# Reworked prologue for weight quantisation: new staging slots, a different split of work between engines, and later scale rows

A Trainium2 kernel in raw Bass, reviewed for correctness before it was run.

## The reference

~~~python
import numpy as np
import jax
import jax.numpy as jnp
def _softmax(x, axis=-1):
    return jax.nn.softmax(x, axis=axis)
def _gelu(x):
    return jax.nn.gelu(x, approximate=True)
def _silu(x):
    return jax.nn.silu(x)
def _sigmoid(x):
    return jax.nn.sigmoid(x)
def _layernorm(x, axis=-1, eps=1e-05):
    m = jnp.mean(x, axis=axis, keepdims=True)
    v = jnp.var(x, axis=axis, keepdims=True)
    return (x - m) / jnp.sqrt(v + eps)
def _scatter_add(tgt, idx, src, axis=0):
    return tgt.at[idx].add(src)
def _segment_sum(src, seg, n):
    return jax.ops.segment_sum(src, seg, n)
kernel_name = 'mk_adaln_ffn_d1_seqx_r4_10e621'
def setup_inputs(seed: int=0):
    np.random.seed(seed)
    _w = jnp.asarray
    def _rec_inputs():
        import jax
        import jax.numpy as jnp
        _rk = jax.random.key(seed)
        x = -7.109e-05 + 0.9999 * jax.random.normal(jax.random.fold_in(_rk, 1), (8, 256, 1024), jnp.float32)
        _lenS = 256 - jax.random.randint(jax.random.fold_in(_rk, 7), (8,), 0, max(1, 256 // 4) + 1, jnp.int32)
        _lenS2 = 256 - jax.random.randint(jax.random.fold_in(_rk, 8), (8,), 0, max(1, 256 // 4) + 1, jnp.int32)
        itok_B_1_14 = jax.random.randint(jax.random.fold_in(_rk, 11), (8,), 1, 15, jnp.int32)
        return (x, itok_B_1_14)
    x, itok_B_1_14 = _rec_inputs()
    def _L0_cond_setup():
        import jax, jax.numpy as jnp
        import numpy as np
        B, S, D_IN = (8, 512, 1024)
        A, D_OUT = (16, 1024)
        key = jax.random.key(seed)
        k1, k2, k3 = jax.random.split(key, 3)
        x = jax.random.normal(k1, (B, S, D_IN), dtype=jnp.float32)
        weight = jax.random.normal(k2, (A, D_OUT, D_IN), dtype=jnp.float32) * 0.02
        adapter_ids = jax.random.randint(k3, (B,), 0, A, dtype=jnp.int64)
        return {'x': x, 'weight': weight, 'adapter_ids': adapter_ids}
    _L0_cond_all = _L0_cond_setup()
    _L0_cond_in = {k: v for k, v in _L0_cond_all.items() if k in ('weight',)}
    del _L0_cond_all
    def _L0_ffn_setup():
        import jax, jax.numpy as jnp
        import numpy as np
        EPS = 1e-05
        QMAX = 127.0
        def _fake_quant_lastdim(x):
            s = jnp.max(jnp.abs(x), axis=-1, keepdims=True) / QMAX
            s = jnp.maximum(s, 1e-08)
            q = jnp.clip(jnp.round(x / s), -QMAX, QMAX) * s
            return q
        def _dyn_quant_linear(x, w, b):
            xq = _fake_quant_lastdim(x)
            wq = _fake_quant_lastdim(w)
            return jnp.einsum('bti,oi->bto', xq, wq) + b
        def _layernorm(x, gamma, beta):
            mu = jnp.mean(x, axis=-1, keepdims=True)
            var = jnp.mean(jnp.square(x - mu), axis=-1, keepdims=True)
            return (x - mu) * jax.lax.rsqrt(var + EPS) * gamma + beta
        key = jax.random.key(seed)
        k1, k2, k3, k4, k5 = jax.random.split(key, 5)
        B, T, INTER, LLM = (8, 64, 1024, 1024)
        return {'vit_embeds': jax.random.normal(k1, (B, T, INTER), jnp.float32), 'gamma': jnp.ones((INTER,), jnp.float32), 'beta': jnp.zeros((INTER,), jnp.float32), 'w1': jax.random.normal(k2, (LLM, INTER), jnp.float32) * 0.02, 'b1': jax.random.normal(k3, (LLM,), jnp.float32) * 0.02, 'w3': jax.random.normal(k4, (LLM, LLM), jnp.float32) * 0.02, 'b3': jax.random.normal(k5, (LLM,), jnp.float32) * 0.02}
    _L0_ffn_all = _L0_ffn_setup()
    _L0_ffn_in = {k: v for k, v in _L0_ffn_all.items() if k in ('gamma', 'beta', 'w1', 'b1', 'w3', 'b3')}
    del _L0_ffn_all
    return {'x': x, 'itok_B_1_14': itok_B_1_14, 'L0_cond_weight': _L0_cond_in['weight'], 'L0_ffn_gamma': _L0_ffn_in['gamma'], 'L0_ffn_beta': _L0_ffn_in['beta'], 'L0_ffn_w1': _L0_ffn_in['w1'], 'L0_ffn_b1': _L0_ffn_in['b1'], 'L0_ffn_w3': _L0_ffn_in['w3'], 'L0_ffn_b3': _L0_ffn_in['b3']}
def reference(x, itok_B_1_14, L0_cond_weight, L0_ffn_gamma, L0_ffn_beta, L0_ffn_w1, L0_ffn_b1, L0_ffn_w3, L0_ffn_b3):
    import jax
    import jax.numpy as jnp
    def _L0_cond_ref(x, weight, adapter_ids):
        import jax, jax.numpy as jnp
        import numpy as np
        B, S, D_IN = (8, 512, 1024)
        A, D_OUT = (16, 1024)
        w = weight[adapter_ids]
        return jnp.einsum('bij,bkj->bik', x, w)
    def _L0_ffn_ref(vit_embeds, gamma, beta, w1, b1, w3, b3):
        import jax, jax.numpy as jnp
        import numpy as np
        EPS = 1e-05
        QMAX = 127.0
        def _fake_quant_lastdim(x):
            s = jnp.max(jnp.abs(x), axis=-1, keepdims=True) / QMAX
            s = jnp.maximum(s, 1e-08)
            q = jnp.clip(jnp.round(x / s), -QMAX, QMAX) * s
            return q
        def _dyn_quant_linear(x, w, b):
            xq = _fake_quant_lastdim(x)
            wq = _fake_quant_lastdim(w)
            return jnp.einsum('bti,oi->bto', xq, wq) + b
        def _layernorm(x, gamma, beta):
            mu = jnp.mean(x, axis=-1, keepdims=True)
            var = jnp.mean(jnp.square(x - mu), axis=-1, keepdims=True)
            return (x - mu) * jax.lax.rsqrt(var + EPS) * gamma + beta
        h = _layernorm(vit_embeds, gamma, beta)
        h = _dyn_quant_linear(h, w1, b1)
        h = jax.nn.gelu(h, approximate=False)
        h = _dyn_quant_linear(h, w3, b3)
        return h
    x = x + _L0_ffn_ref(_L0_cond_ref(x, L0_cond_weight, itok_B_1_14), L0_ffn_gamma, L0_ffn_beta, L0_ffn_w1, L0_ffn_b1, L0_ffn_w3, L0_ffn_b3)
    return x
_drawn_inputs = setup_inputs
def setup_inputs(seed=0):
    import zlib
    import numpy as np
    out = dict(_drawn_inputs(seed))
    spreads = {'L0_ffn_gamma': (1.0, 0.2), 'L0_ffn_beta': (0.0, 0.31)}
    factors = {'L0_ffn_b1': 6.731, 'L0_ffn_b3': 2.972}
    for name, (base, spread) in spreads.items():
        noise = np.random.default_rng([zlib.crc32(name.encode()), seed]).standard_normal(out[name].shape)
        drawn = base * np.exp(spread * noise) if base else spread * noise
        out[name] = jnp.asarray(drawn.astype(out[name].dtype))
    for name, factor in factors.items():
        out[name] = (out[name] * factor).astype(out[name].dtype)
    return out
~~~

## The kernel before

This version passed the check below.

~~~python
from contextlib import ExitStack
import concourse.bass as bass
from concourse import mybir
F32 = mybir.dt.float32
F32R = mybir.dt.float32r
BF16 = mybir.dt.bfloat16
I16 = mybir.dt.int16
I32 = mybir.dt.int32
ALU = mybir.AluOpType
ACT = mybir.ActivationFunctionType
AX_X = mybir.AxisListType.X
P = 128
BLK = 32
BANK = 512
EPS = 1e-5
QMAX = 127.0
SMIN = 1e-8
MAGIC = 12582912.0
def adaln_ffn_kernel(nc, x, ids, weight, gamma, beta, w1, b1, w3, b3, out):
    B, S, D = x.shape
    N_ADAPTERS = weight.shape[0]
    TT = S // P
    KH = D // BANK
    CH = 2
    UNITS = KH * CH
    CB = D // P
    CU = CB // CH
    NQ = P // BLK
    JX = D // NQ
    JQ = JX // CH
    KB = BANK // BLK
    RT = D // P
    PREP = 2 * RT
    PREP_SLOTS = 4
    GROUPS = PREP // PREP_SLOTS
    VECTOR_GROUP = GROUPS - 1
    assert (TT, KH, UNITS) == (2, 2, 4) and CB * S == CU * BANK
    with ExitStack() as ctx:
        def sb(name, shape, dtype):
            return ctx.enter_context(nc.sbuf_tensor(name, shape, dtype))
        def psum(name, shape):
            return ctx.enter_context(nc.psum_tensor(name, shape, F32))
        def sem(name):
            return ctx.enter_context(nc.semaphore(name))
        w_nat = sb("w_nat", [P, 2, KB, JQ], F32)
        w_t = sb("w_t", [P, 2, CU, BANK], F32)
        w_hi = sb("w_hi", [P, UNITS, CU, BANK], F32R)
        w_lo = sb("w_lo", [P, UNITS, CU, BANK], F32R)
        x_hi = sb("x_hi", [P, CB, S], F32R)
        x_lo = sb("x_lo", [P, CB, S], F32R)
        x_res = sb("x_res", [P, TT, D], F32)
        y = sb("y", [P, TT, D], F32)
        a = sb("a", [P, TT, D], F32)
        o = sb("o", [P, TT, D], F32)
        q_t = sb("q_t", [P, TT, CB, P], BF16)
        w_q = [sb(f"w{n}_q", [P, CB, D], BF16) for n in (1, 3)]
        w_scale_row = sb("w_scale_row", [P, 2, D], F32)
        rows = sb("rows", [P, 4, D], F32)
        gamma_row, beta_row, b1_row, b3_row = (rows[:, k] for k in range(4))
        ident = sb("ident", [P, P], F32)
        ident_16 = sb("ident_16", [P, P], BF16)
        ones = sb("ones", [P, P], F32)
        magic = sb("magic", [P, 1], F32)
        minus_half = sb("minus_half", [P, TT], F32)
        minus_one = sb("minus_one", [P, TT], F32)
        eps = sb("eps", [P, TT], F32)
        act_warm = sb("act_warm", [P, 1], F32)
        ids_sb = sb("ids_sb", [1, B], I32)
        stats = sb("stats", [P, TT, KH, 6], F32)
        mean_var = sb("mean_var", [P, TT, 2], F32)
        var_eps = sb("var_eps", [P, TT], F32)
        minus_mean = sb("minus_mean", [P, TT], F32)
        rstd = sb("rstd", [P, TT], F32)
        shift = sb("shift", [P, TT], F32)
        h_max, h_scale, h_inv = (sb(n, [P, TT], F32) for n in ("h_max", "h_scale", "h_inv"))
        g_max, g_scale, g_inv = (sb(n, [P, TT], F32) for n in ("g_max", "g_scale", "g_inv"))
        wq_max, wq_scale, wq_inv = (sb(n, [P, PREP], F32) for n in ("wq_max", "wq_scale", "wq_inv"))
        w3_slots = w_q[1][:].rearrange("p c n -> p (c n)").bitcast(F32).rearrange("p (k n) -> p k n", n=D)
        a_slots, x_slots, o_slots = ([buf[:, k, :] for k in range(TT)] for buf in (a, x_res, o))
        prep_slot = (a_slots + x_slots + [w3_slots[:, k] for k in range(PREP_SLOTS)]
                     + o_slots + a_slots + x_slots + o_slots)
        o_tiles = (8, 9)
        slot_tile_before = [-1] * 10 + [0, 1, 2, 3, 8, 9]
        rows_1 = [y[0:1, 0], y[0:1, 1], w_scale_row[0:1, 0], w_scale_row[0:1, 1]]
        diag = q_t[:].rearrange("p t c n -> p (t c n)").bitcast(F32)
        y_ps = psum("y_ps", [P, KH, TT, BANK])
        work_ps = psum("work_ps", [P, 4, BANK])
        work_pair = work_ps[:, 2:4, :]
        def transposed(n, dtype):
            return work_ps[:, n, :].bitcast(dtype).rearrange("p (c k) -> p c k", k=P)
        ids_loaded = sem("ids_loaded")
        rows_loaded = sem("rows_loaded")
        x_loaded = sem("x_loaded")
        x_res_loaded = sem("x_res_loaded")
        w_loaded = [sem(f"w_loaded{s}") for s in range(2)]
        prep_loaded = [sem(f"prep_loaded{s}") for s in range(PREP)]
        stored = [sem(f"stored{t}") for t in range(TT)]
        consts_zeroed = sem("consts_zeroed")
        consts_ready = sem("consts_ready")
        act_warmed = sem("act_warmed")
        w_transposed = sem("w_transposed")
        w_hi_ready = sem("w_hi_ready")
        w_lo_ready = sem("w_lo_ready")
        w_used = sem("w_used")
        x_transposed = sem("x_transposed")
        x_hi_ready = sem("x_hi_ready")
        x_lo_ready = sem("x_lo_ready")
        x_b3_ready = sem("x_b3_ready")
        y_done = sem("y_done")
        y_copied = sem("y_copied")
        y_stats = sem("y_stats")
        mean_var_ready = sem("mean_var_ready")
        var_eps_ready = sem("var_eps_ready")
        minus_mean_ready = sem("minus_mean_ready")
        rstd_ready = sem("rstd_ready")
        shift_ready = sem("shift_ready")
        normed = sem("normed")
        gamma_done = sem("gamma_done")
        h_ready = sem("h_ready")
        h_max_ready = sem("h_max_ready")
        h_scale_ready = sem("h_scale_ready")
        h_inv_ready = sem("h_inv_ready")
        h_rounded = sem("h_rounded")
        h_transposed = sem("h_transposed")
        h_t_ready = sem("h_t_ready")
        ffn1_done = sem("ffn1_done")
        ffn1_scaled = sem("ffn1_scaled")
        ffn1_biased = sem("ffn1_biased")
        g_ready = sem("g_ready")
        g_max_ready = sem("g_max_ready")
        g_scale_ready = sem("g_scale_ready")
        g_inv_ready = sem("g_inv_ready")
        g_rounded = sem("g_rounded")
        g_transposed = sem("g_transposed")
        g_t_ready = sem("g_t_ready")
        ffn2_done = sem("ffn2_done")
        ffn2_scaled = sem("ffn2_scaled")
        out_scaled = sem("out_scaled")
        out_ready = sem("out_ready")
        wq_max_ready = sem("wq_max_ready")
        wq_scale_ready = sem("wq_scale_ready")
        wq_inv_ready = sem("wq_inv_ready")
        wq_rounded = sem("wq_rounded")
        wq_transposed = sem("wq_transposed")
        wq_ready = sem("wq_ready")
        wq_ready_last = sem("wq_ready_last")
        rows_ready = sem("rows_ready")
        last_gamma_done = sem("last_gamma_done")
        last_scaled = sem("last_scaled")
        last_out_ready = sem("last_out_ready")
        diag_ready = sem("diag_ready")
        scale_row_done = sem("scale_row_done")
        scale_row_ready = sem("scale_row_ready")
        def is_first(b):
            return isinstance(b, int) and b == 0
        def wait_past(eng, semaphore, count):
            if not (isinstance(count, int) and count <= 0):
                eng.wait_ge(semaphore, count)
        x_nat = w_nat[:, 0].rearrange("p kb j -> p (kb j)").rearrange("p (sb j) -> p sb j", j=JX)
        x_nat_first = o[:].rearrange("p t (k j) -> p (t k) j", j=JX)
        x_t, x_t_first = (w_t[:, n].rearrange("p c k -> p (c k)").rearrange("p (c s) -> p c s", s=S)
                          for n in range(2))
        def wait_unit_used(eng, b, u):
            if u % CH == CH - 1:
                wait_past(eng, y_done, UNITS * b + u + 1)
            else:
                wait_past(eng, w_used, KH * b + u // CH + 1)
        block = ctx.enter_context(nc.Block())
        @block.sync
        def _(sp):
            def load_x(b):
                first = is_first(b)
                dst = x_nat_first if first else x_nat
                if not first:
                    sp.wait_ge(w_transposed, UNITS * b + 1)
                for q in range(NQ):
                    src = x[bass.ds(b, 1), :, q * JX:(q + 1) * JX]
                    sp.dma_start(dst[BLK * q:BLK * (q + 1)], src.rearrange("o (sb s) j -> s (o sb) j", s=BLK)
                                 ).then_inc(x_loaded, 16)
            def load_residual(b):
                if is_first(b):
                    sp.wait_ge(wq_transposed, PREP)
                wait_past(sp, out_ready, TT * b)
                src = x[bass.ds(b, 1)].rearrange("o (t p) d -> p (o t) d", p=P)
                sp.dma_start(x_res[:], src).then_inc(x_res_loaded, 16)
            def load_units(b, units):
                adapter = sp.value_load(ids_sb[0:1, bass.ds(b, 1)], min_val=0, max_val=N_ADAPTERS - 1)
                for u in units:
                    kh, ch = divmod(u, CH)
                    n = UNITS * b + u
                    if u == 2 and not is_first(b):
                        sp.wait_ge(x_transposed, b + 1)
                    else:
                        wait_past(sp, w_transposed, n - 1)
                    for q in range(NQ):
                        j0 = q * JX + ch * JQ
                        src = weight[bass.ds(adapter, 1), kh * BANK:(kh + 1) * BANK, j0:j0 + JQ]
                        sp.dma_start(w_nat[BLK * q:BLK * (q + 1), u % 2],
                                     src.rearrange("o (kb s) j -> s (o kb) j", s=BLK)
                                     ).then_inc(w_loaded[u % 2], 16)
            def load_prep(tiles):
                for i in tiles:
                    if i in o_tiles:
                        sp.wait_ge(x_transposed, 1)
                    wait_past(sp, wq_transposed, slot_tile_before[i] + 1)
                    src = (w1, w3)[i // RT][(i % RT) * P:(i % RT + 1) * P, :]
                    sp.dma_start(prep_slot[i], src).then_inc(prep_loaded[i], 16)
            def store(b):
                for t in range(TT):
                    sp.wait_ge(out_ready, TT * b + t + 1)
                    dst = out[bass.ds(b, 1), t * P:(t + 1) * P, :].rearrange("o p d -> (o p) d")
                    sp.dma_start(dst, o[:, t, :]).then_inc(stored[t], 16)
            def store_last():
                for t in range(TT):
                    for half in range(KH):
                        cols = slice(half * BANK, (half + 1) * BANK)
                        sp.wait_ge(last_out_ready, KH * t + half + 1)
                        sp.dma_start(out[B - 1, t * P:(t + 1) * P, cols], o[:, t, cols]).then_inc(stored[t], 16)
            def iteration(b):
                inside = not isinstance(b, int)
                if inside or b + 1 < B:
                    load_units(b + 1, (0, 1))
                if inside or 2 <= b:
                    store(b - 2)
                load_residual(b - 1)
                if inside or b + 1 < B:
                    load_x(b + 1)
                    load_units(b + 1, (3, 2))
            sp.dma_start(ids_sb[:], ids.rearrange("(o n) -> o n", o=1)).then_inc(ids_loaded, 16)
            load_x(0)
            sp.wait_ge(ids_loaded, 16)
            load_units(0, (0, 1))
            for k, src in enumerate((gamma, beta, b1, b3)):
                sp.dma_start(rows_1[k], src.rearrange("(o n) -> o n", o=1)).then_inc(rows_loaded, 16)
            load_prep(range(0, 4))
            load_units(0, (2,))
            load_prep(range(4, 8))
            load_units(0, (3,))
            load_prep(range(8, 12))
            load_units(1, (0,))
            load_prep(range(12, 16))
            load_units(1, (1,))
            load_x(1)
            load_units(1, (3, 2))
            iteration(1)
            with sp.Fori(2, B - 1) as b:
                iteration(b)
            iteration(B - 1)
            iteration(B)
            store_last()
            for t in range(TT):
                sp.wait_ge(stored[t], 16 * (B - 1 + KH))
        @block.gpsimd
        def _(pool):
            def normalisers(b):
                mean, variance = (mean_var[:, :, k:k + 1].rearrange("p t o -> p (t o)") for k in (0, 1))
                pool.wait_ge(mean_var_ready, TT * (b + 1))
                pool.tensor_tensor(var_eps[:], variance, eps[:], ALU.add).then_inc(var_eps_ready, 1)
                pool.tensor_tensor(minus_mean[:], mean, minus_one[:], ALU.mult).then_inc(minus_mean_ready, 1)
                pool.wait_ge(var_eps_ready, b + 1)
                wait_past(pool, normed, TT * b)
                pool.tensor_tensor(rstd[:], var_eps[:], minus_half[:], ALU.pow).then_inc(rstd_ready, 1)
                pool.wait_ge(minus_mean_ready, b + 1)
                pool.wait_ge(rstd_ready, b + 1)
                pool.tensor_tensor(shift[:], minus_mean[:], rstd[:], ALU.mult).then_inc(shift_ready, 1)
            def scale_and_shift(f):
                for t in range(TT):
                    n = TT * f + t + 1
                    pool.wait_ge(normed, n)
                    pool.tensor_tensor(y[:, t, :], y[:, t, :], gamma_row, ALU.mult).then_inc(gamma_done, 1)
                    pool.wait_ge(gamma_done, n)
                    pool.tensor_tensor(y[:, t, :], y[:, t, :], beta_row, ALU.add).then_inc(h_ready, 1)
            def finish(f):
                for t in range(TT):
                    n = TT * f + t + 1
                    pool.wait_ge(ffn2_scaled, n)
                    pool.tensor_tensor(o[:, t, :], o[:, t, :], w_scale_row[:, 1, :], ALU.mult
                                       ).then_inc(out_scaled, 1)
                    pool.wait_ge(out_scaled, n)
                    pool.wait_ge(x_b3_ready, n)
                    pool.tensor_tensor(o[:, t, :], o[:, t, :], x_res[:, t, :], ALU.add).then_inc(out_ready, 1)
            def residual(f):
                pool.wait_ge(x_res_loaded, 16 * (f + 1))
                for t in range(TT):
                    pool.tensor_tensor(x_res[:, t, :], x_res[:, t, :], b3_row, ALU.add).then_inc(x_b3_ready, 1)
            def add_b1(f):
                for t in range(TT):
                    pool.wait_ge(ffn1_scaled, KH * (TT * f + t + 1))
                    pool.tensor_tensor(a[:, t, :], a[:, t, :], b1_row, ALU.add).then_inc(ffn1_biased, 1)
            def low_w(b, u):
                n = UNITS * b + u
                pool.wait_ge(w_hi_ready, n + 1)
                pool.wait_ge(w_lo_ready, n)
                pool.tensor_tensor(w_lo[:, u], w_t[:, u % 2], w_hi[:, u].bitcast(F32), ALU.subtract
                                   ).then_inc(w_lo_ready, 1)
            def diagonal(n):
                pool.wait_ge(wq_scale_ready, GROUPS // 2 * (n + 1))
                wait_past(pool, scale_row_done, n)
                pool.tensor_tensor(diag.rearrange("p (i k) -> p i k", k=P),
                                  ident[:].unsqueeze(1).broadcast_to([P, RT, P]),
                                  wq_scale[:, RT * n:RT * (n + 1)].unsqueeze(2).broadcast_to([P, RT, P]),
                                  ALU.mult).then_inc(diag_ready, 1)
            def iteration(b):
                scale_and_shift(b - 1)
                if not isinstance(b, int) or 2 <= b:
                    finish(b - 2)
                add_b1(b - 1)
                residual(b - 1)
                normalisers(b)
            pool.memset(ident[:], 0.0).then_inc(consts_zeroed, 1)
            pool.memset(ident_16[:], 0.0).then_inc(consts_zeroed, 1)
            pool.memset(ones[:], 1.0).then_inc(consts_ready, 1)
            pool.memset(magic[:], MAGIC).then_inc(consts_ready, 1)
            pool.memset(minus_half[:], -0.5).then_inc(consts_ready, 1)
            pool.memset(minus_one[:], -1.0).then_inc(consts_ready, 1)
            pool.memset(eps[:], EPS).then_inc(consts_ready, 1)
            pool.wait_ge(consts_zeroed, 2)
            for eye in (ident, ident_16):
                pool.affine_select(out=eye[:], in_=eye[:], compare_op=ALU.not_equal, fill=1.0, base=0,
                                   pattern=[[-1, P]], channel_multiplier=1).then_inc(consts_ready, 1)
            pool.wait_ge(consts_ready, 7)
            pool.wait_ge(rows_loaded, 64)
            for k in range(4):
                pool.partition_broadcast(rows[:, k], rows_1[k]).then_inc(rows_ready, 1)
            low_w(0, 1)
            low_w(0, 2)
            diagonal(0)
            low_w(0, 3)
            low_w(1, 0)
            diagonal(1)
            low_w(1, 1)
            normalisers(0)
            iteration(1)
            with pool.Fori(2, B - 1) as b:
                iteration(b)
            iteration(B - 1)
            pool.wait_ge(normed, TT * B)
            pool.tensor_tensor(y[:, 1, :], y[:, 1, :], gamma_row, ALU.mult).then_inc(last_gamma_done, 1)
            finish(B - 2)
            residual(B - 1)
        @block.scalar
        def _(act):
            def split_w(b, u):
                n = UNITS * b + u
                act.wait_ge(w_transposed, n + 1)
                wait_unit_used(act, b - 1, u)
                act.activation(w_hi[:, u], w_t[:, u % 2], ACT.Copy).then_inc(w_hi_ready, 1)
            def split_x(b):
                act.wait_ge(x_transposed, b + 1)
                wait_past(act, y_done, UNITS * b)
                act.activation(x_hi[:], x_t_first if is_first(b) else x_t, ACT.Copy).then_inc(x_hi_ready, 1)
            def copy_y(b, kh):
                for t in range(TT):
                    act.wait_ge(y_done, UNITS * b + TT * kh + t + 1)
                    if kh == 0:
                        wait_past(act, h_transposed, TT * (b - 1) + t + 1)
                    act.activation(y[:, t, kh * BANK:(kh + 1) * BANK], y_ps[:, kh, t, :], ACT.Copy
                                   ).then_inc(y_copied, 1)
            def normalise(b):
                for t in range(TT):
                    act.wait_ge(shift_ready, b + 1)
                    act.wait_ge(y_copied, UNITS * b + TT * (KH - 1) + t + 1)
                    act.activation(y[:, t, :], y[:, t, :], ACT.Identity, scale=rstd[:, t:t + 1],
                                   bias=shift[:, t:t + 1]).then_inc(normed, 1)
            def round_h(f, t):
                act.wait_ge(h_inv_ready, TT * f + t + 1)
                act.activation(y[:, t, :], y[:, t, :], ACT.Identity, scale=h_inv[:, t:t + 1], bias=magic[:]
                               ).then_inc(h_rounded, 1)
            def round_g(f, t):
                act.wait_ge(g_inv_ready, TT * f + t + 1)
                act.activation(a[:, t, :], a[:, t, :], ACT.Identity, scale=g_inv[:, t:t + 1], bias=magic[:]
                               ).then_inc(g_rounded, 1)
            def take_h(f, t):
                act.wait_ge(h_transposed, TT * f + t + 1)
                wait_past(act, ffn2_done, KH * (TT * (f - 1) + t + 1))
                act.activation(q_t[:, t], transposed(t, I16), ACT.Copy
                               ).then_inc(h_t_ready, 1)
            def take_g(f, t):
                act.wait_ge(g_transposed, TT * f + t + 1)
                act.wait_ge(ffn1_done, KH * (TT * f + t + 1))
                act.activation(q_t[:, t], transposed(t, I16), ACT.Copy
                               ).then_inc(g_t_ready, 1)
            def gelu(f, t):
                act.wait_ge(ffn1_biased, TT * f + t + 1)
                act.activation(a[:, t, :], a[:, t, :], ACT.Gelu).then_inc(g_ready, 1)
            def scale_ffn2(f, t):
                act.wait_ge(ffn2_done, KH * (TT * f + t + 1))
                wait_past(act, stored[t], 16 * f)
                act.activation(o[:, t, :].rearrange("p (h k) -> p h k", k=BANK), y_ps[:, t], ACT.Identity,
                               scale=g_scale[:, t:t + 1]).then_inc(ffn2_scaled, 1)
            def round_prep(tiles):
                for i in tiles:
                    slot = prep_slot[i]
                    act.wait_ge(wq_inv_ready, i // PREP_SLOTS + 1)
                    act.activation(slot, slot, ACT.Identity, scale=wq_inv[:, i:i + 1], bias=magic[:]
                                   ).then_inc(wq_rounded, 1)
            def take_prep(tiles):
                for i in tiles:
                    act.wait_ge(wq_transposed, i + 1)
                    act.activation(w_q[i // RT][:, :, (i % RT) * P:(i % RT + 1) * P], transposed(i % PREP_SLOTS, I16), ACT.Copy).then_inc(wq_ready, 1)
            def take_scale_row(n):
                act.wait_ge(scale_row_done, n + 1)
                act.activation(w_scale_row[:, n, :].rearrange("p (h k) -> p h k", k=BANK), y_ps[:, 1 - n], ACT.Copy
                               ).then_inc(scale_row_ready, 1)
            def iteration(b):
                inside = not isinstance(b, int)
                cond, ffn, more = inside or b < B, inside or 1 <= b <= B, inside or b + 1 < B
                last = not inside and b == B
                f = b - 1
                if cond:
                    split_w(b, 2)
                if ffn:
                    round_h(f, 0)
                    take_h(f, 0)
                if cond:
                    split_w(b, 3)
                if ffn:
                    round_h(f, 1)
                if cond:
                    copy_y(b, 0)
                if ffn:
                    take_h(f, 1)
                if more:
                    split_w(b + 1, 0)
                if ffn:
                    gelu(f, 0)
                if more:
                    split_w(b + 1, 1)
                if ffn:
                    round_g(f, 0)
                    gelu(f, 1)
                    round_g(f, 1)
                    take_g(f, 0)
                if cond:
                    copy_y(b, 1)
                if more:
                    split_x(b + 1)
                if ffn:
                    take_g(f, 1)
                if ffn and not last:
                    scale_ffn2(f, 0)
                if cond:
                    normalise(b)
                if ffn and not last:
                    scale_ffn2(f, 1)
            act.wait_ge(consts_ready, 7)
            act.activation(act_warm[:], magic[:], ACT.Copy).then_inc(act_warmed, 1)
            split_x(0)
            split_w(0, 0)
            split_w(0, 1)
            round_prep(range(0, 4))
            split_w(0, 2)
            take_prep(range(0, 4))
            round_prep(range(4, 8))
            split_w(0, 3)
            take_prep(range(4, 8))
            act.wait_ge(rows_ready, 4)
            take_scale_row(0)
            round_prep(range(8, 12))
            copy_y(0, 0)
            split_w(1, 0)
            take_prep(range(8, 12))
            split_w(1, 1)
            take_scale_row(1)
            copy_y(0, 1)
            split_x(1)
            normalise(0)
            iteration(1)
            with act.Fori(2, B - 1) as b:
                iteration(b)
            for b in range(B - 1, B + 1):
                iteration(b)
        @block.vector
        def _(dve):
            def transpose_w(b, u):
                n = UNITS * b + u
                dve.wait_ge(w_loaded[u % 2], 16 * NQ * (2 * b + u // 2 + 1))
                wait_past(dve, w_lo_ready, n - 1)
                if u == (1 if is_first(b) else 2):
                    dve.wait_ge(x_lo_ready, b + 1)
                dve.transpose(w_t[:, u % 2].rearrange("p c (kb s) -> p kb c s", s=BLK),
                              w_nat[:, u % 2].rearrange("p kb (c r) -> p kb c r", r=BLK)
                              ).then_inc(w_transposed, 1)
            def low_w(b, u):
                dve.wait_ge(w_hi_ready, UNITS * b + u + 1)
                dve.tensor_tensor(w_lo[:, u], w_t[:, u % 2], w_hi[:, u].bitcast(F32), ALU.subtract
                                  ).then_inc(w_lo_ready, 1)
            def transpose_x(b):
                dve.wait_ge(x_loaded, 16 * NQ * (b + 1))
                first = is_first(b)
                src = x_nat_first if first else x_nat
                if not first:
                    dve.wait_ge(w_lo_ready, UNITS * b + 1)
                dst = x_t_first if first else x_t
                dve.transpose(dst.rearrange("p c (sb s) -> p sb c s", s=BLK),
                              src.rearrange("p sb (c r) -> p sb c r", r=BLK)).then_inc(x_transposed, 1)
            def low_x(b):
                dve.wait_ge(x_hi_ready, b + 1)
                dve.tensor_tensor(x_lo[:], x_t_first if is_first(b) else x_t, x_hi[:].bitcast(F32), ALU.subtract).then_inc(x_lo_ready, 1)
            def statistics(b, kh):
                for t in range(TT):
                    dve.wait_ge(y_copied, UNITS * b + TT * kh + t + 1)
                    if kh == 0:
                        wait_past(dve, mean_var_ready, TT * (b - 1) + t + 1)
                    dve.bn_stats(stats[:, t, kh, :], y[:, t, kh * BANK:(kh + 1) * BANK]).then_inc(y_stats, 1)
            def mean_and_variance(b):
                dve.wait_ge(consts_ready, 7)
                dve.wait_ge(y_stats, UNITS * (b + 1))
                wait_past(dve, shift_ready, b)
                for t in range(TT):
                    dve.bn_aggr(mean_var[:, t, :], stats[:, t].rearrange("p h s -> p (h s)")
                                ).then_inc(mean_var_ready, 1)
            def scales(maximum, scale, inverse, n, max_n, max_ready, scale_ready, inv_ready):
                dve.wait_ge(max_ready, max_n)
                dve.tensor_scalar(scale, maximum, 1.0 / QMAX, SMIN, ALU.mult, ALU.max).then_inc(scale_ready, 1)
                dve.wait_ge(scale_ready, n)
                dve.reciprocal(inverse, scale).then_inc(inv_ready, 1)
            def scales_h(f, t):
                dve.wait_ge(h_ready, TT * f + t + 1)
                dve.tensor_reduce(h_max[:, t:t + 1], y[:, t, :], AX_X, ALU.max, apply_absolute_value=True
                                  ).then_inc(h_max_ready, 1)
                n = TT * f + t + 1
                scales(h_max[:, t:t + 1], h_scale[:, t:t + 1], h_inv[:, t:t + 1], n, n,
                       h_max_ready, h_scale_ready, h_inv_ready)
            def scales_g(f, t):
                dve.wait_ge(g_ready, TT * f + t + 1)
                dve.tensor_reduce(g_max[:, t:t + 1], a[:, t, :], AX_X, ALU.max, apply_absolute_value=True
                                  ).then_inc(g_max_ready, 1)
                n = TT * f + t + 1
                scales(g_max[:, t:t + 1], g_scale[:, t:t + 1], g_inv[:, t:t + 1], n, n,
                       g_max_ready, g_scale_ready, g_inv_ready)
            def scales_prep(g):
                for k in range(PREP_SLOTS):
                    i = PREP_SLOTS * g + k
                    dve.wait_ge(prep_loaded[i], 16)
                    dve.tensor_reduce(wq_max[:, i:i + 1], prep_slot[i], AX_X, ALU.max, apply_absolute_value=True
                                      ).then_inc(wq_max_ready, 1)
                group = slice(PREP_SLOTS * g, PREP_SLOTS * (g + 1))
                scales(wq_max[:, group], wq_scale[:, group], wq_inv[:, group], g + 1, PREP_SLOTS * (g + 1),
                       wq_max_ready, wq_scale_ready, wq_inv_ready)
            def round_prep(g):
                dve.wait_ge(wq_inv_ready, g + 1)
                for i in range(PREP_SLOTS * g, PREP_SLOTS * (g + 1)):
                    dve.tensor_scalar(prep_slot[i], prep_slot[i], wq_inv[:, i:i + 1], magic[:],
                                      ALU.mult, ALU.add).then_inc(wq_rounded, 1)
            def take_prep(g):
                for k in range(PREP_SLOTS):
                    i = PREP_SLOTS * g + k
                    dve.wait_ge(wq_transposed, i + 1)
                    dve.tensor_copy(w_q[i // RT][:, :, (i % RT) * P:(i % RT + 1) * P], transposed(k, I16)
                                    ).then_inc(wq_ready_last, 1)
            def rescale1(f, t):
                ps = y_ps[:, 1] if t == 0 else work_pair
                for half in range(KH):
                    cols = slice(half * BANK, (half + 1) * BANK)
                    dve.wait_ge(ffn1_done, KH * (TT * f + t) + half + 1)
                    dve.scalar_tensor_tensor(a[:, t, cols], ps[:, half, :], h_scale[:, t:t + 1],
                                             w_scale_row[:, 0, cols], ALU.mult, ALU.mult
                                             ).then_inc(ffn1_scaled, 1)
            def iteration(b):
                inside = not isinstance(b, int)
                cond, ffn, more = inside or b < B, inside or 1 <= b <= B, inside or b + 1 < B
                f = b - 1
                if cond:
                    transpose_w(b, 2)
                if ffn:
                    scales_h(f, 0)
                if cond:
                    low_w(b, 2)
                    transpose_w(b, 3)
                if ffn:
                    scales_h(f, 1)
                if cond:
                    low_w(b, 3)
                    statistics(b, 0)
                if more:
                    transpose_w(b + 1, 0)
                if ffn:
                    rescale1(f, 0)
                if more:
                    transpose_w(b + 1, 1)
                if ffn:
                    rescale1(f, 1)
                    scales_g(f, 0)
                if more:
                    low_w(b + 1, 0)
                if ffn:
                    scales_g(f, 1)
                if more:
                    transpose_x(b + 1)
                    low_w(b + 1, 1)
                if cond:
                    statistics(b, 1)
                    mean_and_variance(b)
                if more:
                    low_x(b + 1)
            def last_ffn():
                f = B - 1
                dve.wait_ge(normed, TT * f + 1)
                dve.tensor_tensor(y[:, 0, :], y[:, 0, :], gamma_row, ALU.mult).then_inc(gamma_done, 1)
                dve.wait_ge(gamma_done, TT * f + 1)
                dve.tensor_tensor(y[:, 0, :], y[:, 0, :], beta_row, ALU.add).then_inc(h_ready, 1)
                scales_h(f, 0)
                dve.wait_ge(last_gamma_done, 1)
                dve.tensor_tensor(y[:, 1, :], y[:, 1, :], beta_row, ALU.add).then_inc(h_ready, 1)
                scales_h(f, 1)
                for t in range(TT):
                    rescale1(f, t)
                    dve.wait_ge(ffn1_scaled, KH * (TT * f + t + 1))
                    dve.tensor_tensor(a[:, t, :], a[:, t, :], b1_row, ALU.add).then_inc(ffn1_biased, 1)
                for t in range(TT):
                    scales_g(f, t)
                for t in range(TT):
                    dve.wait_ge(stored[t], 16 * f)
                    dve.wait_ge(x_b3_ready, TT * f + t + 1)
                    for half in range(KH):
                        cols = slice(half * BANK, (half + 1) * BANK)
                        dve.wait_ge(ffn2_done, KH * (TT * f + t) + half + 1)
                        dve.scalar_tensor_tensor(o[:, t, cols], y_ps[:, t, half, :], g_scale[:, t:t + 1],
                                                 w_scale_row[:, 1, cols], ALU.mult, ALU.mult
                                                 ).then_inc(last_scaled, 1)
                        dve.wait_ge(last_scaled, KH * t + half + 1)
                        dve.tensor_tensor(o[:, t, cols], o[:, t, cols], x_res[:, t, cols], ALU.add
                                          ).then_inc(last_out_ready, 1)
            transpose_x(0)
            transpose_w(0, 0)
            low_x(0)
            low_w(0, 0)
            transpose_w(0, 1)
            scales_prep(0)
            transpose_w(0, 2)
            scales_prep(1)
            transpose_w(0, 3)
            scales_prep(2)
            transpose_w(1, 0)
            statistics(0, 0)
            scales_prep(3)
            dve.wait_ge(consts_ready, 7)
            round_prep(VECTOR_GROUP)
            transpose_w(1, 1)
            transpose_x(1)
            take_prep(VECTOR_GROUP)
            statistics(0, 1)
            mean_and_variance(0)
            low_x(1)
            dve.wait_ge(w_lo_ready, UNITS + 2)
            dve.wait_ge(scale_row_ready, 2)
            iteration(1)
            with dve.Fori(2, B - 1) as b:
                iteration(b)
            iteration(B - 1)
            last_ffn()
        @block.tensor
        def _(pe):
            def adapter_unit(b, u, t):
                kh, ch = divmod(u, CH)
                for c in range(CU):
                    tokens = slice(t * P, (t + 1) * P)
                    hi, lo = x_hi[:, CU * ch + c, tokens], x_lo[:, CU * ch + c, tokens]
                    begin, end = ch == 0 and c == 0, ch == CH - 1 and c == CU - 1
                    ps = y_ps[:, kh, t, :]
                    pe.matmul(ps, hi, w_hi[:, u, c], start=begin, stop=False)
                    pe.matmul(ps, hi, w_lo[:, u, c], start=False, stop=False)
                    last = pe.matmul(ps, lo, w_hi[:, u, c], start=False, stop=end)
                if ch == CH - 1:
                    last.then_inc(y_done, 1)
                elif t == TT - 1:
                    last.then_inc(w_used, 1)
            def transpose_tile(src, n, done):
                halves = src.bitcast(BF16).rearrange("p (k two) -> p k two", two=2)[:, :, 0]
                blocks = transposed(n, BF16)
                for c in range(CB):
                    last = pe.transpose(blocks[:, c, :], halves[:, c * P:(c + 1) * P], ident_16[:])
                last.then_inc(done, 1)
            def ffn_half(t, w, ps, half, done):
                for c in range(CB):
                    last = pe.matmul(ps[:, half, :], q_t[:, t, c, :], w[:, c, half * BANK:(half + 1) * BANK],
                                     start=c == 0, stop=c == CB - 1)
                last.then_inc(done, 1)
            def transpose_h(f, t):
                pe.wait_ge(h_rounded, TT * f + t + 1)
                transpose_tile(y[:, t, :], t, h_transposed)
            def transpose_g(f, t):
                pe.wait_ge(g_rounded, TT * f + t + 1)
                transpose_tile(a[:, t, :], t, g_transposed)
            def prepare(tiles):
                for i in tiles:
                    pe.wait_ge(wq_rounded, i + 1)
                    wait_past(pe, wq_ready, i + 1 - PREP_SLOTS)
                    transpose_tile(prep_slot[i], i % PREP_SLOTS, wq_transposed)
            def scale_row(n):
                pe.wait_ge(diag_ready, n + 1)
                for half in range(KH):
                    last = pe.matmul(y_ps[:, 1 - n, half, :], ones[:], diag[:, half * BANK:(half + 1) * BANK],
                                     start=True, stop=True)
                last.then_inc(scale_row_done, 1)
            def adapter_waits(b, u):
                pe.wait_ge(w_lo_ready, UNITS * b + u + 1)
                if u == 0:
                    pe.wait_ge(x_lo_ready, b + 1)
                    wait_past(pe, ffn2_scaled, TT * (b - 2) + 1)
                elif u == 2:
                    wait_past(pe, ffn1_scaled, KH * (TT * (b - 1) + 1))
            def iteration(b):
                inside = not isinstance(b, int)
                cond, ffn = inside or b < B, inside or 1 <= b <= B
                f = b - 1
                if cond:
                    adapter_waits(b, 0)
                    adapter_unit(b, 0, 0)
                    adapter_unit(b, 0, 1)
                    adapter_waits(b, 1)
                    adapter_unit(b, 1, 0)
                if ffn:
                    if is_first(f):
                        pe.wait_ge(wq_ready, PREP - PREP_SLOTS)
                        pe.wait_ge(wq_ready_last, PREP_SLOTS)
                    transpose_h(f, 0)
                if cond:
                    adapter_unit(b, 1, 1)
                if ffn:
                    pe.wait_ge(y_copied, UNITS * (f + 1))
                    wait_past(pe, ffn2_scaled, TT * f)
                    pe.wait_ge(h_t_ready, TT * f + 1)
                    ffn_half(0, w_q[0], y_ps[:, 1], 0, ffn1_done)
                    transpose_h(f, 1)
                    ffn_half(0, w_q[0], y_ps[:, 1], 1, ffn1_done)
                    pe.wait_ge(h_t_ready, TT * f + 2)
                    for half in range(KH):
                        ffn_half(1, w_q[0], work_pair, half, ffn1_done)
                if cond:
                    adapter_waits(b, 2)
                    adapter_unit(b, 2, 0)
                    adapter_unit(b, 2, 1)
                    adapter_waits(b, 3)
                    adapter_unit(b, 3, 0)
                if ffn:
                    transpose_g(f, 0)
                if cond:
                    adapter_unit(b, 3, 1)
                if ffn:
                    transpose_g(f, 1)
                    if cond:
                        pe.wait_ge(y_copied, UNITS * b + TT)
                    pe.wait_ge(g_t_ready, TT * f + 1)
                    for half in range(KH):
                        ffn_half(0, w_q[1], y_ps[:, 0], half, ffn2_done)
                    pe.wait_ge(g_t_ready, TT * f + 2)
                    if cond:
                        pe.wait_ge(y_copied, UNITS * (b + 1))
                    for half in range(KH):
                        ffn_half(1, w_q[1], y_ps[:, 1], half, ffn2_done)
            pe.wait_ge(consts_ready, 7)
            for u in range(UNITS):
                if u == 2:
                    pe.wait_ge(scale_row_ready, 1)
                adapter_waits(0, u)
                for t in range(TT):
                    adapter_unit(0, u, t)
                prepare(range(PREP_SLOTS * u, PREP_SLOTS * (u + 1)))
                if u == 1:
                    scale_row(0)
            pe.wait_ge(y_copied, TT)
            scale_row(1)
            pe.wait_ge(scale_row_ready, 2)
            iteration(1)
            with pe.Fori(2, B - 1) as b:
                iteration(b)
            for b in range(B - 1, B + 1):
                iteration(b)
_INPUTS = ("x", "itok_B_1_14", "L0_cond_weight", "L0_ffn_gamma", "L0_ffn_beta",
           "L0_ffn_w1", "L0_ffn_b1", "L0_ffn_w3", "L0_ffn_b3")
def kernel(**inputs):
    import numpy as np
    import concourse.bacc as bacc
    from concourse.bass_utils import run_bass_kernel_spmd
    nc = bacc.Bacc("TRN2", target_bir_lowering=False, num_devices=1)
    arrays, args = {}, []
    for name in _INPUTS:
        array = np.ascontiguousarray(inputs[name])
        arrays[f"in_{name}"] = array
        args.append(nc.dram_tensor(f"in_{name}", array.shape, mybir.dt.from_np(array.dtype),
                                   kind="ExternalInput").ap())
    out = nc.dram_tensor("out", arrays["in_x"].shape, F32, kind="ExternalOutput").ap()
    adaln_ffn_kernel(nc, *args, out)
    return run_bass_kernel_spmd(nc, [arrays], core_ids=[0]).results[0]["out"]
~~~

## The change

The change reworks how the sixteen w1/w3 tiles are staged, rounded and transposed while batch 0 is computed. Tiles 8 to 11 now go to `o` and `y`, which are still free, so their loads need not wait for earlier tiles to be transposed. VectorE takes over rounding for the third group as well as the fourth. The two scale rows move into the first loop iteration, using `o` for the diagonals and `work_ps` for the products, so that TensorE does not stall on them between batch 0's adapter units.

~~~diff
--- before.py
+++ after.py
@@ -75,15 +75,11 @@
         h_max, h_scale, h_inv = (sb(n, [P, TT], F32) for n in ("h_max", "h_scale", "h_inv"))
         g_max, g_scale, g_inv = (sb(n, [P, TT], F32) for n in ("g_max", "g_scale", "g_inv"))
         wq_max, wq_scale, wq_inv = (sb(n, [P, PREP], F32) for n in ("wq_max", "wq_scale", "wq_inv"))
         w3_slots = w_q[1][:].rearrange("p c n -> p (c n)").bitcast(F32).rearrange("p (k n) -> p k n", n=D)
-        a_slots, x_slots, o_slots = ([buf[:, k, :] for k in range(TT)] for buf in (a, x_res, o))
-        prep_slot = (a_slots + x_slots + [w3_slots[:, k] for k in range(PREP_SLOTS)]
-                     + o_slots + a_slots + x_slots + o_slots)
-        o_tiles = (8, 9)
-        slot_tile_before = [-1] * 10 + [0, 1, 2, 3, 8, 9]
+        prep_slot = [buf[:, k] for buf in (a, x_res, w3_slots[:, :TT], w3_slots[:, TT:2 * TT], o, y, a, x_res)
+                     for k in range(TT)]
         rows_1 = [y[0:1, 0], y[0:1, 1], w_scale_row[0:1, 0], w_scale_row[0:1, 1]]
-        diag = q_t[:].rearrange("p t c n -> p (t c n)").bitcast(F32)
         y_ps = psum("y_ps", [P, KH, TT, BANK])
         work_ps = psum("work_ps", [P, 4, BANK])
         work_pair = work_ps[:, 2:4, :]
         def transposed(n, dtype):
@@ -199,11 +195,12 @@
                                      src.rearrange("o (kb s) j -> s (o kb) j", s=BLK)
                                      ).then_inc(w_loaded[u % 2], 16)
             def load_prep(tiles):
                 for i in tiles:
-                    if i in o_tiles:
+                    if i == 2 * PREP_SLOTS:
                         sp.wait_ge(x_transposed, 1)
-                    wait_past(sp, wq_transposed, slot_tile_before[i] + 1)
+                        sp.wait_ge(rows_ready, 4)
+                    wait_past(sp, wq_transposed, i + 1 - 3 * PREP_SLOTS)
                     src = (w1, w3)[i // RT][(i % RT) * P:(i % RT + 1) * P, :]
                     sp.dma_start(prep_slot[i], src).then_inc(prep_loaded[i], 16)
             def store(b):
                 for t in range(TT):
@@ -294,10 +291,10 @@
                 pool.tensor_tensor(w_lo[:, u], w_t[:, u % 2], w_hi[:, u].bitcast(F32), ALU.subtract
                                    ).then_inc(w_lo_ready, 1)
             def diagonal(n):
                 pool.wait_ge(wq_scale_ready, GROUPS // 2 * (n + 1))
-                wait_past(pool, scale_row_done, n)
-                pool.tensor_tensor(diag.rearrange("p (i k) -> p i k", k=P),
+                pool.wait_ge(wq_transposed, 2 * PREP_SLOTS + n + 1)
+                pool.tensor_tensor(o[:, n].rearrange("p (i k) -> p i k", k=P),
                                   ident[:].unsqueeze(1).broadcast_to([P, RT, P]),
                                   wq_scale[:, RT * n:RT * (n + 1)].unsqueeze(2).broadcast_to([P, RT, P]),
                                   ALU.mult).then_inc(diag_ready, 1)
             def iteration(b):
@@ -323,10 +320,10 @@
             for k in range(4):
                 pool.partition_broadcast(rows[:, k], rows_1[k]).then_inc(rows_ready, 1)
             low_w(0, 1)
             low_w(0, 2)
+            low_w(0, 3)
             diagonal(0)
-            low_w(0, 3)
             low_w(1, 0)
             diagonal(1)
             low_w(1, 1)
             normalisers(0)
@@ -399,9 +396,9 @@
                     act.wait_ge(wq_transposed, i + 1)
                     act.activation(w_q[i // RT][:, :, (i % RT) * P:(i % RT + 1) * P], transposed(i % PREP_SLOTS, I16), ACT.Copy).then_inc(wq_ready, 1)
             def take_scale_row(n):
                 act.wait_ge(scale_row_done, n + 1)
-                act.activation(w_scale_row[:, n, :].rearrange("p (h k) -> p h k", k=BANK), y_ps[:, 1 - n], ACT.Copy
+                act.activation(w_scale_row[:, n, :].rearrange("p (h k) -> p h k", k=BANK), work_ps[:, KH * n:KH * (n + 1)], ACT.Copy
                                ).then_inc(scale_row_ready, 1)
             def iteration(b):
                 inside = not isinstance(b, int)
                 cond, ffn, more = inside or b < B, inside or 1 <= b <= B, inside or b + 1 < B
@@ -409,8 +406,11 @@
                 f = b - 1
                 if cond:
                     split_w(b, 2)
                 if ffn:
+                    if is_first(f):
+                        for n in range(2):
+                            take_scale_row(n)
                     round_h(f, 0)
                     take_h(f, 0)
                 if cond:
                     split_w(b, 3)
@@ -450,19 +450,16 @@
             split_w(0, 1)
             round_prep(range(0, 4))
             split_w(0, 2)
             take_prep(range(0, 4))
+            split_w(0, 3)
             round_prep(range(4, 8))
-            split_w(0, 3)
             take_prep(range(4, 8))
-            act.wait_ge(rows_ready, 4)
-            take_scale_row(0)
-            round_prep(range(8, 12))
+            split_w(1, 0)
+            act.wait_ge(wq_transposed, 3 * PREP_SLOTS)
             copy_y(0, 0)
-            split_w(1, 0)
             take_prep(range(8, 12))
             split_w(1, 1)
-            take_scale_row(1)
             copy_y(0, 1)
             split_x(1)
             normalise(0)
             iteration(1)
@@ -550,8 +547,10 @@
                     dve.tensor_copy(w_q[i // RT][:, :, (i % RT) * P:(i % RT + 1) * P], transposed(k, I16)
                                     ).then_inc(wq_ready_last, 1)
             def rescale1(f, t):
                 ps = y_ps[:, 1] if t == 0 else work_pair
+                if is_first(f):
+                    dve.wait_ge(scale_row_ready, 2)
                 for half in range(KH):
                     cols = slice(half * BANK, (half + 1) * BANK)
                     dve.wait_ge(ffn1_done, KH * (TT * f + t) + half + 1)
                     dve.scalar_tensor_tensor(a[:, t, cols], ps[:, half, :], h_scale[:, t:t + 1],
@@ -631,21 +630,21 @@
             transpose_w(0, 2)
             scales_prep(1)
             transpose_w(0, 3)
             scales_prep(2)
+            dve.wait_ge(consts_ready, 7)
+            round_prep(2)
             transpose_w(1, 0)
+            scales_prep(3)
+            round_prep(3)
+            transpose_w(1, 1)
             statistics(0, 0)
-            scales_prep(3)
-            dve.wait_ge(consts_ready, 7)
-            round_prep(VECTOR_GROUP)
-            transpose_w(1, 1)
             transpose_x(1)
-            take_prep(VECTOR_GROUP)
             statistics(0, 1)
             mean_and_variance(0)
             low_x(1)
+            take_prep(VECTOR_GROUP)
             dve.wait_ge(w_lo_ready, UNITS + 2)
-            dve.wait_ge(scale_row_ready, 2)
             iteration(1)
             with dve.Fori(2, B - 1) as b:
                 iteration(b)
             iteration(B - 1)
@@ -682,17 +681,17 @@
                 transpose_tile(y[:, t, :], t, h_transposed)
             def transpose_g(f, t):
                 pe.wait_ge(g_rounded, TT * f + t + 1)
                 transpose_tile(a[:, t, :], t, g_transposed)
-            def prepare(tiles):
-                for i in tiles:
+            def prepare(g):
+                for i in range(PREP_SLOTS * g, PREP_SLOTS * (g + 1)):
                     pe.wait_ge(wq_rounded, i + 1)
                     wait_past(pe, wq_ready, i + 1 - PREP_SLOTS)
                     transpose_tile(prep_slot[i], i % PREP_SLOTS, wq_transposed)
             def scale_row(n):
                 pe.wait_ge(diag_ready, n + 1)
                 for half in range(KH):
-                    last = pe.matmul(y_ps[:, 1 - n, half, :], ones[:], diag[:, half * BANK:(half + 1) * BANK],
+                    last = pe.matmul(work_ps[:, KH * n + half, :], ones[:], o[:, n, half * BANK:(half + 1) * BANK],
                                      start=True, stop=True)
                 last.then_inc(scale_row_done, 1)
             def adapter_waits(b, u):
                 pe.wait_ge(w_lo_ready, UNITS * b + u + 1)
@@ -714,8 +713,11 @@
                 if ffn:
                     if is_first(f):
                         pe.wait_ge(wq_ready, PREP - PREP_SLOTS)
                         pe.wait_ge(wq_ready_last, PREP_SLOTS)
+                        for n in range(2):
+                            scale_row(n)
+                        pe.wait_ge(scale_row_ready, 2)
                     transpose_h(f, 0)
                 if cond:
                     adapter_unit(b, 1, 1)
                 if ffn:
@@ -749,21 +751,22 @@
                     if cond:
                         pe.wait_ge(y_copied, UNITS * (b + 1))
                     for half in range(KH):
                         ffn_half(1, w_q[1], y_ps[:, 1], half, ffn2_done)
+            def first_unit(u):
+                adapter_waits(0, u)
+                for t in range(TT):
+                    adapter_unit(0, u, t)
             pe.wait_ge(consts_ready, 7)
-            for u in range(UNITS):
-                if u == 2:
-                    pe.wait_ge(scale_row_ready, 1)
-                adapter_waits(0, u)
-                for t in range(TT):
-                    adapter_unit(0, u, t)
-                prepare(range(PREP_SLOTS * u, PREP_SLOTS * (u + 1)))
-                if u == 1:
-                    scale_row(0)
+            first_unit(0)
+            prepare(0)
+            first_unit(1)
+            first_unit(2)
+            prepare(1)
+            first_unit(3)
+            prepare(2)
+            prepare(3)
             pe.wait_ge(y_copied, TT)
-            scale_row(1)
-            pe.wait_ge(scale_row_ready, 2)
             iteration(1)
             with pe.Fori(2, B - 1) as b:
                 iteration(b)
             for b in range(B - 1, B + 1):
~~~

## The check

The check is the build for the chip, then a run in the instruction-level simulator with its race detector on. The run must end, and the outputs must be finite and agree with the reference within bounds. The ways it can end:

A. it passes
B. a data race: two accesses to the same memory (SBUF, PSUM or DRAM) that nothing orders, a PSUM bank conflict among them
C. a semaphore race: a wait that different increments can meet, or an increment or clear that is not ordered with a wait and can change what the wait sees
D. deadlock or hang: instructions wait on each other for ever, whether the build finds the cycle, the simulator stops, or the run times out
E. NaN or inf turns up in an output or on the way
F. wrong values: finite, but they differ from the reference by more than the check allows
G. a read of memory that was never written or still holds another tile's data, or an access out of bounds
H. the build refuses the kernel: no space, an operand or instruction that the hardware rules do not allow, or a check of the builder such as low-precision accumulation
I. the chip stops the program with an error

## The review, before the run

**Rounding semaphore `wq_rounded` (least trust).** TensorE waits `pe.wait_ge(wq_rounded, i + 1)` and takes the count to mean that tiles 0..i are rounded. ScalarE now increments it for tiles 0–7 (`round_prep(range(0, 4))`, `round_prep(range(4, 8))`). VectorE increments it for tiles 8–15 (`round_prep(2)`, `round_prep(3)`). The count is sound only if VectorE's first increment follows ScalarE's eighth.

These are the main waits VectorE passes before `round_prep(2)`:
- `low_x(0)` and `low_w(0, 0)` wait for `x_hi_ready` 1 and `w_hi_ready` 1.
- `transpose_w(0, 3)` needs `w_lo_ready` 2. That is gpsimd's `low_w(0, 1)`, which needs ScalarE's `split_w(0, 1)`.
- `scales_prep(2)` needs `prep_loaded[8..11]`. SP guards those loads with `x_transposed` 1 and `rows_ready` 4. The wait `i + 1 - 3 * PREP_SLOTS` gives -3, -2, -1 and 0, so it emits nothing. Earlier in SP's stream, `load_units(0, (3,))` waits only for `w_transposed` 2.
- `consts_ready` 7 and VectorE's own `wq_inv_ready` 3.

The latest ScalarE instruction this chain implies is `split_w(0, 1)`, which precedes ScalarE's first rounding. ScalarE's second group comes after `take_prep(range(0, 4))` and `split_w(0, 3)`, and the latter waits for VectorE's `transpose_w(0, 3)`. Group 1 on ScalarE and group 2 on VectorE therefore run side by side.

With numbers: ScalarE has given 4. TensorE stands in `prepare(1)` at `wq_rounded >= 5`. VectorE finishes tiles 8–11 and the count is 8. All four waits for tiles 4–7 can pass while `w3_slots` still holds raw w1, or while ScalarE is rewriting it. The transpose would then take low halves of unrounded floats.

`round_prep(3)` does not help. Its loads need only `wq_transposed` 1..4, and `transpose_w(1, 0)` needs `w_lo_ready` 3, which implies ScalarE's group 0 but not group 1.

In the old order, `statistics(0, 0)` stood before VectorE's rounding. Its wait on `y_copied` came from `copy_y(0, 0)`, which followed all of ScalarE's rounding, and that closed the gap. Now `statistics(0, 0)` comes after both VectorE groups. Elsewhere such handovers are ordered (`pool.wait_ge(w_lo_ready, n)`) or use a separate semaphore (`wq_ready_last`). Likely timing is also close, but the missing order does not depend on timing.

**Staging slots.**
- `o` (tiles 8, 9) was batch 0's x staging; `x_transposed` 1 covers it.
- `y` (10, 11) held gamma and beta; `rows_ready` 4 covers the broadcast. `copy_y(0, 0)` follows `act.wait_ge(wq_transposed, 3 * PREP_SLOTS)`.
- `a` and `x_res` (12–15) are reloaded after `wq_transposed` 1..4. `load_residual(0)` waits for all 16.
- `w3_slots` (4–7) is overwritten by tile 8's take after `wq_transposed` 9.

**Diagonals.** `o[:, n]` is written after `wq_transposed` 9 + n, when its tile has been read. `wq_scale_ready` 2 and 4 cover the scales. `scale_ffn2` overwrites `o` only after `ffn2_done`, later in TensorE's stream.

**PSUM.** `scale_row` writes `work_ps` banks 0–1 and 2–3 after `wq_ready` 12 and `wq_ready_last` 4, so all takes are finished. TensorE then waits for `scale_row_ready` 2 before `transpose_h` reuses the banks. ScalarE may read banks 0–1 while TensorE writes 2–3; these are different banks, which the Trainium skill's "PSUM — Partial Sum Buffer" page allows.

**`w_scale_row`.** The dropped `rows_ready` wait is covered through tile 8's load and `wq_transposed`. `rescale1` waits for `scale_row_ready` 2 in the first trip.

**Deadlock.** `prepare(2)` needs `wq_ready` 8, which ScalarE gives before its wait for 12. `prepare(3)` needs takes 8–11, which follow `copy_y(0, 0)`. Gpsimd's `low_w(1, 0)` follows `wq_transposed` 9, with no path back. ScalarE reaches `take_scale_row` after `split_w(1, 2)`, which needs nothing TensorE is withholding. No cycle found.

**Shapes and numerics.** `o[:, n]` is [128, 1024], viewed as 8 × 128. Each matmul fills 512 fp32 columns, one bank. The arithmetic is unchanged, except that tiles 8–11 are now rounded by VectorE.

The count is ambiguous between two engines, so the wait itself is the likeliest first report. The unordered accesses to tiles 4–7 follow from it.

A 5%, B 10%, C 78%, D 2%, E 1%, F 2%, G 1%, H 1%, I 0%

Forecast: C.

## The result

The version failed with a semaphore race.

~~~text
SemaphoreRace: DVE (I-1213) increments semaphore 169:wq_rounded from 8 to 9 and is not ordered after PE (I-1627)'s wait for it >= 1, which can be met by Activation (I-830) (incremented it to 1) and also by this update: on hardware the wait may pass after either.
~~~

## The repair

A later version passed the same check. Against the failing version:

~~~diff
--- before.py
+++ after.py
@@ -136,7 +136,7 @@
         wq_max_ready = sem("wq_max_ready")
         wq_scale_ready = sem("wq_scale_ready")
         wq_inv_ready = sem("wq_inv_ready")
-        wq_rounded = sem("wq_rounded")
+        wq_rounded = [sem(f"wq_rounded{g}") for g in range(GROUPS)]
         wq_transposed = sem("wq_transposed")
         wq_ready = sem("wq_ready")
         wq_ready_last = sem("wq_ready_last")
@@ -390,7 +390,7 @@
                     slot = prep_slot[i]
                     act.wait_ge(wq_inv_ready, i // PREP_SLOTS + 1)
                     act.activation(slot, slot, ACT.Identity, scale=wq_inv[:, i:i + 1], bias=magic[:]
-                                   ).then_inc(wq_rounded, 1)
+                                   ).then_inc(wq_rounded[i // PREP_SLOTS], 1)
             def take_prep(tiles):
                 for i in tiles:
                     act.wait_ge(wq_transposed, i + 1)
@@ -539,7 +539,7 @@
                 dve.wait_ge(wq_inv_ready, g + 1)
                 for i in range(PREP_SLOTS * g, PREP_SLOTS * (g + 1)):
                     dve.tensor_scalar(prep_slot[i], prep_slot[i], wq_inv[:, i:i + 1], magic[:],
-                                      ALU.mult, ALU.add).then_inc(wq_rounded, 1)
+                                      ALU.mult, ALU.add).then_inc(wq_rounded[g], 1)
             def take_prep(g):
                 for k in range(PREP_SLOTS):
                     i = PREP_SLOTS * g + k
@@ -684,7 +684,7 @@
                 transpose_tile(a[:, t, :], t, g_transposed)
             def prepare(g):
                 for i in range(PREP_SLOTS * g, PREP_SLOTS * (g + 1)):
-                    pe.wait_ge(wq_rounded, i + 1)
+                    pe.wait_ge(wq_rounded[g], i % PREP_SLOTS + 1)
                     wait_past(pe, wq_ready, i + 1 - PREP_SLOTS)
                     transpose_tile(prep_slot[i], i % PREP_SLOTS, wq_transposed)
             def scale_row(n):
~~~

## Why

The fault is one counter, `wq_rounded`, raised by two engines, with nothing that puts VectorE's first increment after ScalarE's last. ScalarE raises it for tiles 0–7 in `round_prep(range(0, 4))` and `round_prep(range(4, 8))`. VectorE raises it for tiles 8–15 in `round_prep(2)` and `round_prep(3)`. TensorE reads it in `prepare` through `pe.wait_ge(wq_rounded, i + 1)`, which treats a count of n as "tiles 0 to n-1 are rounded".

The wait in the message, ">= 1", is the wait for tile 0 in `prepare(0)`. The Activation increment to 1 is ScalarE's first rounding, tile 0.

The DVE increment must belong to tiles 8–11:
- SP loads tile 12 after `wait_past(sp, wq_transposed, i + 1 - 3 * PREP_SLOTS)`, which is 12 + 1 - 12 = 1.
- That count comes from TensorE's transpose of tile 0, which follows the wait in question.
- VectorE waits for that load in `scales_prep(3)`, so the increments of `round_prep(3)` are ordered after the wait.
- For tiles 8–11 the same expression gives -3, -2, -1 and 0, so no wait is emitted.

The other waits in front of `round_prep(2)` do not help. `transpose_w(0, 3)` needs `w_lo_ready` 2. That reaches gpsimd's `low_w(0, 1)` and ScalarE's `split_w(0, 1)`, which stands before ScalarE's first rounding. The load guards `x_transposed` and `rows_ready`, and VectorE's own `wq_inv_ready`, imply no rounding on ScalarE and no transpose on TensorE. The wait for tile 0 could therefore be met by VectorE's rounding of another tile, which is what the tool reports.

The version before shared the counter as well, but there VectorE rounded only the last group, after `statistics(0, 0)`. That call waits for `copy_y(0, 0)`, which followed all twelve of ScalarE's roundings. The change gave VectorE a second group and moved `statistics(0, 0)` behind both, so this order was lost.

"From 8 to 9" fits tile 8 after all eight ScalarE increments. It would also fit tile 9, 10 or 11 after seven, six or five of them. Tile 8 is the likelier reading, since its increment lacks the same order and comes first. If so, the simulated run happened to keep the right sequence, and the objection is to the missing order. The output does not settle this, and no wrong value is shown.

The repair replaces the counter by `[sem(f"wq_rounded{g}") for g in range(GROUPS)]`, four semaphores. ScalarE raises `wq_rounded[i // PREP_SLOTS]`, so groups 0 and 1. VectorE raises `wq_rounded[g]`, so groups 2 and 3. TensorE waits for `wq_rounded[g]` to reach `i % PREP_SLOTS + 1`. Each semaphore now has one incrementing engine that works in tile order, so a count names exactly the tiles rounded.

This is a cure and does more than silence the check: each transpose is now tied to the rounding of its own tile. The declaration, both increments and the wait belong together, and nothing in the diff is unrelated. One semaphore per engine should also serve (not run).

## On a chip

Yes, it could do harm on a chip: the Trainium skill's "Trainium Architecture — The Big Picture" says that engines run in parallel and synchronise only through semaphores, and the tool's message says that on hardware the wait may pass after either increment. By the code, TensorE could then transpose the low halves of a tile not yet rounded, or one ScalarE is still rewriting, and ScalarE would then copy wrong integers into `w_q`, which nothing in the code checks for. Whether chip timing would ever bring this about is not shown.

## The review in hindsight

The forecast was right, and so was the cause. The deciding step was to list the waits in front of VectorE's `round_prep(2)` that could reach another engine and follow them back to ScalarE, ending at "`split_w(0, 1)`, which precedes ScalarE's first rounding". Evaluating the load guard as -3, -2, -1 and 0 closed the other route.

One real flaw is the scope. From that chain it follows that VectorE may increment before ScalarE rounds any tile, so the waits for tiles 0–3 are exposed as well. The review worked out only "All four waits for tiles 4–7 can pass" and named accesses to tiles 4–7 alone, whereas the tool names the wait for >= 1, tile 0. "Likely timing is also close" had nothing to rest on.

## What to carry to other kernels

When work moves from one engine to another, list every semaphore that both now increment. For each such semaphore, find, at every handover, the wait that puts one engine's next increment after the other's previous one, and check that it still stands before the moved code. A count that stands for "tiles 0 to n-1 are done" holds only while the increments of those tiles come before any others by construction; a simulated run in which the count climbs as intended does not supply that order. If the two streams are meant to overlap, give each engine its own semaphore, or each group that one engine handles alone.
